# A change to a kernel

A Trainium2 kernel in raw Bass. Each change is traced through the code before it is run; then its result is given, and at the end why.

## The inputs

From the reference program:

~~~python
kernel_name = 'mk_seq_preln_d2_jaxref_r8_b31a83'
~~~

The reference program's inputs, by name, type and shape:

~~~text
L0_attn_x: float32 [16, 256, 128]
L0_attn_Wqkv: float32 [128, 384]
L0_attn_bqkv: float32 [384]
L0_attn_Wout: float32 [128, 128]
L0_attn_bout: float32 [128]
L0_ffn_wf: float32 [128, 128]
L0_ffn_uf: float32 [128, 128]
L0_ffn_bf: float32 [128]
L0_ffn_wi: float32 [128, 128]
L0_ffn_ui: float32 [128, 128]
L0_ffn_bi: float32 [128]
L0_ffn_wc: float32 [128, 128]
L0_ffn_uc: float32 [128, 128]
L0_ffn_bc: float32 [128]
L0_ffn_wo: float32 [128, 128]
L0_ffn_uo: float32 [128, 128]
L0_ffn_bo: float32 [128]
L0_ffn_in_c: float32 [128]
L1_attn_w_qkv: float32 [384, 128]
L1_attn_w_out: float32 [128, 128]
L1_ffn_Wr: float32 [128, 16]
L1_ffn_br: float32 [16]
L1_ffn_W1: float32 [16, 128, 256]
L1_ffn_b1: float32 [16, 256]
L1_ffn_W2: float32 [16, 256, 128]
L1_ffn_b2: float32 [16, 128]
~~~

## The kernel

This version passes the check below. Parts that the changes do not touch are left out, as marked.

~~~python
from contextlib import ExitStack
import concourse.bass as bass
from concourse import mybir
F32 = mybir.dt.float32
BF16 = mybir.dt.bfloat16
I32 = mybir.dt.int32
U32 = mybir.dt.uint32
ALU = mybir.AluOpType
ACT = mybir.ActivationFunctionType
AX = mybir.AxisListType
P = 128
B = 16
# ... lines 13 to 37 left out
class Signal:
    def __init__(self, nc, ctx, name, per=1):
        self.sem = ctx.enter_context(nc.semaphore(name))
        self.per = per
    def at(self, b, part=None):
        value = b * self.per + (self.per if part is None else part)
        assert not isinstance(value, int) or value > 0
        return value
    def due(self, b, part=None):
        value = b * self.per + (self.per if part is None else part)
        return not isinstance(value, int) or value > 0
def steady(eng, t):
    eng.nop(nofuse=True)
def both_tokens(X, b):
    return X[:, bass.ds(2 * b, TT), :].rearrange("p i d -> p d i")
# ... lines 53 to 62 left out
def identity(pool, t):
# ... lines 64 to 66 left out
    pool.affine_select(out=t["ident"][:, :], in_=t["ident"][:, :], compare_op=ALU.not_equal, fill=1.0, base=0, pattern=[[-1, P]],
                       channel_multiplier=1).then_inc(t["consts"].sem, 1)
def constants(pool, t, w):
# ... lines 70 to 80 left out
    for m in (w["region"], t["count"]):
        pool.iota(m[:, :], pattern=[[REGION, E]], base=0, channel_multiplier=0, allow_small_or_imprecise_dtypes=True)\
            .then_inc(t["count_set"].sem, 1)
    pool.wait_ge(t["const_steps"].sem, n)
    pool.affine_select(out=t["ident16"][:, :], in_=t["ident16"][:, :], compare_op=ALU.not_equal, fill=1.0, base=0, pattern=[[-1, P]],
                       channel_multiplier=1).then_inc(t["consts"].sem, 1)
    pool.affine_select(out=w["before"][:, :], in_=w["before"][:, :], compare_op=ALU.is_gt, fill=0.0, base=0,
                       pattern=[[1, P]], channel_multiplier=-1).then_inc(t["consts"].sem, 1)
    for step, (op, base, sign) in enumerate(((ALU.is_ge, 0, 1), (ALU.is_ge, HD - 1, -1))):
        m = w["kv_mask"][:, 0:D].rearrange("p (h d) -> p h d", d=HD)
        pool.affine_select(out=m, in_=m, compare_op=op, fill=0.0, base=base, pattern=[[-HD * sign, H], [0, HD]],
                           channel_multiplier=sign).then_inc(t["consts"].sem, 1)
        pool.affine_select(out=w["kv_mask"][:, D:D + H], in_=w["kv_mask"][:, D:D + H], compare_op=op, fill=0.0, base=base,
                           pattern=[[-HD * sign, H]], channel_multiplier=sign).then_inc(t["consts"].sem, 1)
        pool.wait_ge(t["consts"].sem, 5 + 2 * step)
def attention_and_recurrence(nc, ctx, t, out_dbg=None):
# ... lines 97 to 100 left out
    with ExitStack() as scope:
# ... lines 102 to 189 left out
        def active(n, lag):
            return not isinstance(n, int) or 0 <= n - lag < B
        def at(n, first):
            return isinstance(n, int) and n == first
# ... lines 194 to 196 left out
        def in_small(n, s):
            return s == SMALL or isinstance(n, int) and n < 3 and s % 2 == 1
# ... lines 199 to 204 left out
        def _(sp):
# ... lines 206 to 211 left out
            def iteration(n, r):
# ... lines 213 to 244 left out
                if active(n, -1):
                    b, q = n + 1, (r + 1) % RING
                    sp.wait_ge(parts_out.sem, parts_out.at(b))
                    if isinstance(n, int) and b < RING:
# ... lines 249 to 266 left out
        def _(pool):
# ... lines 268 to 276 left out
            def layer_norm(b, mv, root, dst, rt, nm):
# ... lines 278 to 280 left out
                pool.tensor_tensor(dst[:, :, :], X[:, bass.ds(2 * b, 2), :], wide(mv[:, :, 1]), ALU.subtract).then_inc(nm.sem, 1)
# ... lines 282 to 300 left out
            def iteration(n, r):
# ... lines 302 to 338 left out
                if active(n, 2):
# ... lines 340 to 345 left out
                    pool.tensor_tensor(xb[q][:, :, :], X[:, bass.ds(2 * b, 2), :],
# ... lines 347 to 358 left out
        def _(dve):
# ... lines 360 to 402 left out
            def iteration(n, r):
# ... lines 404 to 408 left out
                for s in range(8):
# ... lines 410 to 442 left out
                    if s == 6 and active(n, 3):
# ... lines 444 to 446 left out
                        dve.tensor_tensor(X[:, bass.ds(2 * b, 2), :], p_tok[:, 0:S].rearrange("p (i d) -> p i d", i=TT), xb[r][:, :, :], ALU.add)\
# ... lines 448 to 457 left out
        def _(act):
# ... lines 459 to 489 left out
            def iteration(n, r):
                for s in range(8):
# ... lines 492 to 509 left out
                    if s == 1 and active(n, 0):
# ... lines 511 to 513 left out
                        if isinstance(n, int) and n < RING:
# ... lines 515 to 566 left out
        def _(pe):
# ... lines 568 to 759 left out
            def iteration(n, r):
                if at(n, -1):
                    pe.wait_ge(consts.sem, 1)
                for _ in range(IDLE_IN_FILL.get(n, 0) if isinstance(n, int) else 0):
                    pe.matmul(p_exp[:, 0:P], ident[:, :], ident[:, :], start=True, stop=True)
                for s in range(8):
                    if active(n, 2):
                        if s == 0:
                            pe.wait_ge(maxrow_in.sem, maxrow_in.at(n - 2))
                        scores(n - 2, (r - 2) % RING, s)
                    b, q, u, on_now = unit_of(n, r, s)
                    if on_now:
                        bank_free(n, s, b, u)
                        if at(b, 0) and u == 0:
                            for _ in range(IDLE_IN_FILL[-1]):
                                pe.matmul(p_exp[:, 0:P], ident[:, :], ident[:, :], start=True, stop=True)
                        if u == 0:
                            pe.wait_ge(stack_in.sem, stack_in.at(b))
                            if isinstance(n, int) and n < RING:
                                pe.wait_ge(fill_set[q].sem, fill_set[q].at(0))
                        maxima(b, q, u, p_small if in_small(n, s) else p_max)
                    if s == 1 and active(n, 3):
                        weigh(n - 3, r, 6)
                        weigh(n - 3, r, 7)
                    for u in WEIGHED_IN.get(s, ()) if active(n, 2) else ():
                        weigh(n - 2, (r - 2) % RING, u)
                    if s % 2 == 0:
                        whole_array(n, r, s)
            pipeline(pe, iteration)
E = 16
HID = 256
TOP = 2
TOKENS = B * S
REGION = TOKENS + P
TILES = 80
MOST_TILES = (TOP * TOKENS + E * (P - 1)) // P
ROW = D + 2
NOWHERE = 4 * TOKENS
PAIR = 2
STORED = 3
Z2 = 3 * D
PACK = 4
PLAN_STEPS = 18
# ... lines 803 to 812 stand in the diff
EXPERT = HID + 2 + 2 * D
EXPERT_ROW = EXPERT + D // 2
def linear_attention_and_routing(nc, ctx, t):
    def sig(name, per=1):
        return Signal(nc, ctx, name, per)
    with ExitStack() as scope:
        def psum(name, cols=512):
            return scope.enter_context(nc.psum_tensor(name, [P, cols], F32))
        def tmp(name, shape, dt=F32):
            return scope.enter_context(nc.sbuf_tensor(name, shape, dt))
        X, XN2T, state, ident = t["X"], t["XN2T"], t["state"], t["ident"]
        w = t["w2"]
        count = t["count"]
        disp = t["disp"]
        uoh = tmp("uoh", [P, D])
        KVones = [tmp(f"KVones_{r}", [P, TT, D + H]) for r in range(PAIR)]
        hT = [tmp(f"hT_{r}", [P, S]) for r in range(PAIR)]
        mv = [tmp(f"mv_{r}", [P, 2 * TT, 3]) for r in range(PAIR)]
        roots = tmp("roots", [P, B + 3, 3, 2 * TT])
        root = [roots[:, m, :, :] for m in range(B + 3)]
        t["roots"] = roots
        xn3 = [tmp(f"xn3_{r}", [P, TT, D]) for r in range(PAIR)]
        xn3T = [tmp(f"xn3T_{r}", [P, S]) for r in range(PAIR)]
        t1, t2 = tmp("t1", [P, TT, 2 * D]), tmp("t2", [P, TT, 2 * D])
        rot = [tmp(f"rot_{r}", [P, TT, 2 * D]) for r in range(PAIR)]
        ex, rl = tmp("ex", [P, TT, 2 * D]), tmp("rl", [P, TT, 2 * D])
        feat = [tmp(f"feat_{r}", [P, TT, 2 * D]) for r in range(PAIR)]
        KVm = tmp("KVm", [P, D + H])
        qfT = tmp("qfT", [P, S])
        den, on3, on3T = tmp("den", [P, TT, H]), tmp("on3", [P, TT, D]), tmp("on3T", [P, S])
        pay = [tmp(f"pay_{r}", [P, TOP, TT, ROW]) for r in range(STORED)]
        xn4T = tmp("xn4T", [P, S])
        ids = tmp("ids", [P, B, TOP, TT], I32)
        logits, odds, z = tmp("logits", [P, TT, E]), tmp("odds", [P, TOP, TT]), tmp("z", [P, TT])
        best = tmp("best", [P, TT, 8])
# ... lines 848 to 851 left out
        pos = [tmp(f"pos_{r}", [P, TT, TOP], U32) for r in range(STORED)]
# ... lines 853 to 867 left out
        sent = [sig(f"sent{q}", 16 * TT * TOP) for q in range(STORED)]
        t["pos_s"], t["sent"], t["rank_p"], t["nm4"] = pos_s, sent, rank_p, nm4
# ... lines 870 to 875 left out
        tablef = [tmp("tablef0", [1, 2, EARLY + PACK]), tmp("tablef1", [1, 2, TILES - EARLY + PACK])]
# ... lines 877 to 880 left out
        table = t["table"]
        ends, ends_s, pads = tmp("ends", [1, E], I32), sig("ends_s"), sig("pads", 16 * E)
        t["ends"], t["ends_s"], t["pads"] = ends, ends_s, pads
# ... lines 884 to 886 left out
        def active(n, lag):
            return not isinstance(n, int) or 0 <= n - lag < B
        def at(n, first):
            return isinstance(n, int) and n == first
# ... lines 891 to 909 left out
            then(dve.tensor_scalar(counti[:, :], full[:, :], more, least, ALU.add, ALU.max))
            then(dve.tensor_scalar(counti[:, :], counti[:, :], 7, None, ALU.logical_shift_right))
            then(dve.tensor_copy(tiles[0][:, lead:], counti[:, :]))
        def add_up(then, dve):
            for j, s in enumerate((1, 2, 4, 8)):
                a, b = tiles[j % 2], tiles[(j + 1) % 2]
                then(dve.tensor_tensor(b[:, lead:], a[:, lead:], a[:, lead - s:lead - s + E], ALU.add))
        def place_tiles(then, dve, at, step):
            if step == 0:
                then(dve.tensor_scalar(passed[:, 1:], tiles[0][:, lead:], w["iota_t"][:, 0:1], None, ALU.is_le))
            if step == 1:
                then(dve.tensor_reduce(at[:, 0:1], passed[:, 1:], AX.X, ALU.add))
            if step == 2:
                then(dve.tensor_tensor(which[:, :], passed[:, 0:E], passed[:, 1:], ALU.subtract))
            if step == 3:
                then(dve.tensor_tensor(which[:, :], which[:, :], offset[:, :], ALU.mult))
            if step == 4:
                then(dve.tensor_reduce(prevt[:, :], which[:, :], AX.X, ALU.add))
            if step == 5:
                then(dve.scalar_tensor_tensor(out=at[:, 1:2], in0=at[:, 0:1], scalar=float(STRIDE), in1=prevt[:, :], op0=ALU.mult, op1=ALU.add))
            if step == 6:
                then(dve.tensor_scalar(at[:, 1:2], at[:, 1:2], w["iota_t"][:, 0:1], float(E * STRIDE), ALU.add, ALU.min))
            if step == 7:
                then(dve.tensor_scalar(at[:, 0:1], at[:, 0:1], float(E - 1), None, ALU.min))
        def pack_table(dve, i, n):
            tf, mark = tablef[i], row_s[i].sem
            dve.memset(tf[:, :, n:n + PACK], 0.0).then_inc(mark, 1)
            dve.wait_ge(table_p[i].sem, table_p[i].at(0))
            dve.tensor_copy(tf[:, 0:2, 0:n], p_h[0:1, 0:2 * n].rearrange("p (a t) -> p a t", a=2)).then_inc(mark, 1)
            for j, (ahead, n_tiles) in enumerate(((1, n + 2), (2, n))):
                dve.wait_ge(mark, 2 + j)
                dve.scalar_tensor_tensor(out=tf[:, 0, 0:n_tiles], in0=tf[:, 0, ahead:n_tiles + ahead], scalar=float(E ** ahead),
                                         in1=tf[:, 0, 0:n_tiles], op0=ALU.mult, op1=ALU.add).then_inc(mark, 1)
            dve.scalar_tensor_tensor(out=tf[:, 1, 0:n], in0=tf[:, 1, 1:n + 1], scalar=float(1 << PLACE_BITS),
                                     in1=tf[:, 1, 0:n], op0=ALU.mult, op1=ALU.add).then_inc(mark, 1)
            dve.wait_ge(mark, 5)
            dve.tensor_copy(tablei[:, :, i * EARLY:i * EARLY + n], tf[:, :, 0:n]).then_inc(table.sem, 1)
        def plan_early(dve, then, n, site):
            step = (n - EARLY_OF - 5) * SITES + site
            if step == 0:
                dve.wait_ge(pos_s.sem, pos_s.at(EARLY_OF - 1, 1))
                dve.wait_ge(zeros_set.sem, zeros_set.at(0))
                then(dve.tensor_tensor(full[:, :], place[(EARLY_OF - 1) % PAIR][:, TT, :], w["region"][:, :], ALU.subtract))
            if step == 1:
                then(dve.tensor_scalar(counti[:, :], full[:, :], 0.0, 0.0, ALU.add, ALU.max))
            if step == 2:
                then(dve.tensor_scalar(counti[:, :], counti[:, :], 7, None, ALU.logical_shift_right))
            if step == 3:
                then(dve.tensor_copy(tiles[0][:, lead:], counti[:, :]))
            if 4 <= step < 8:
                a, b, s = tiles[step % 2], tiles[(step + 1) % 2], 1 << step - 4
                then(dve.tensor_tensor(b[:, lead:], a[:, lead:], a[:, lead - s:lead - s + E], ALU.add))
            if step == 8:
                then(dve.tensor_scalar(capped[:, :], tiles[0][:, lead - 1:], float(EARLY), None, ALU.min))
            if step == 9:
                then(dve.tensor_scalar(offset[:, :], tiles[0][:, lead - 1:lead - 1 + E], -1.0, None, ALU.mult))
            if 10 <= step < 18:
                place_tiles(then, dve, here[0], step - 10)
            if step == 18:
                then(dve.tensor_tensor(taken[:, :], capped[:, 1:], capped[:, 0:E], ALU.subtract))
        def plan_rest(dve, then, half):
            if half == 0:
                dve.wait_ge(pos_s.sem, pos_s.at(B - 1, 1))
                dve.tensor_copy(ends[:, :], counts[0:1, :]).then_inc(ends_s.sem, 1)
                count_tiles(then, dve, counts, float(P - 1), float(P))
                then(dve.tensor_tensor(tiles[0][:, lead:], tiles[0][:, lead:], taken[:, :], ALU.subtract))
                add_up(then, dve)
            if half == 1:
                then(dve.tensor_tensor(offset[:, :], taken[:, :], tiles[0][:, lead - 1:lead - 1 + E], ALU.subtract))
                for step in range(8):
                    place_tiles(then, dve, here[1], step)
        def rest_planner(dve):
            then = stepper(dve, plan)
            return lambda half: plan_rest(dve, then, half)
        def rest_turned(pe):
            pe.wait_ge(plan.sem, plan.at(0, PLAN_STEPS))
            pe.wait_ge(row_s[0].sem, row_s[0].at(0, 2))
            table_turned(pe, 1, TILES - EARLY)
# ... lines 988 to 1007 left out
        def _(sp):
            sp.dma_start(w["b_all"][:, :], t["b2_dram"][0]).then_inc(w["biases_in"].sem, 16)
            for dst, src in t["w3_loads"]:
                sp.dma_start(dst, src).then_inc(w["loaded3"].sem, 16)
            sp.wait_ge(fill_set.sem, fill_set.at(0))
            sp.dma_start(disp[E * REGION:E * REGION + P, :], w["fill"][:, 0, :]).then_inc(w["loaded3"].sem, 16)
            sp.wait_ge(bsplit.sem, bsplit.at(0))
            for i in range(PARTS):
                sp.dma_start(w["bp"][i:i + 1, :, :].bitcast(BF16), bparts[:, i, :]).then_inc(w["loaded3"].sem, 16)
            then["sp"](sp)
        @block.gpsimd
        def _(pool):
# ... lines 1020 to 1027 left out
            pool.memset(w["fill"][:, :, 0:D + 1], 0.0).then_inc(fill_set.sem, 1)
            pool.memset(w["fill"][:, :, D + 1:ROW].bitcast(I32), NOWHERE).then_inc(fill_set.sem, 1)
# ... lines 1030 to 1035 left out
            pool.tensor_copy(bparts[:, 1, :], brest[:, :]).then_inc(bsplit.sem, 1)
            pool.wait_ge(bsplit.sem, bsplit.at(0, 4))
            pool.tensor_tensor(brest[:, :], brest[:, :], bparts[:, 1, :], ALU.subtract).then_inc(bsplit.sem, 1)
            pool.wait_ge(bsplit.sem, bsplit.at(0, 5))
            pool.tensor_copy(bparts[:, 2, :], brest[:, :]).then_inc(bsplit.sem, 1)
            def scatter(b, i, k):
                q = b % STORED
                pool.indirect_dma_start(out=disp, out_offset=bass.IndirectOffsetOnAxis(ap=pos[q][:, i, k:k + 1], axis=0),
                                        in_=pay[q][:, k, i, :], in_offset=None).then_inc(sent[q].sem, 16)
            def root_power(m, q):
                if not (active(m, 0) or active(m, 3)):
                    return
                pool.wait_ge(var_s.sem, var_s.at(m))
                pool.tensor_tensor(root[m][:, 0, :], root[m][:, 2, :], t["power"][:, :], ALU.pow).then_inc(power_s.sem, 1)
            def iteration(n, r):
                o = 1 - r
                root_power(n, r)
                if active(n, 5):
                    b = n - 5
                    pool.wait_ge(pos_s.sem, pos_s.at(b))
                    pool.wait_ge(ids_up.sem, ids_up.at(b))
                    for i in range(TT):
                        for k in range(TOP):
                            scatter(b, i, k)
            pipeline(pool, iteration, 5)
            then["pool"](pool)
        @block.vector
        def _(dve):
            def root_shift(m):
                if not (active(m, 0) or active(m, 3)):
                    return
                dve.wait_ge(power_s.sem, power_s.at(m))
                dve.scalar_tensor_tensor(out=root[m][:, 1, :], in0=mv[m % PAIR][:, :, 1], scalar=-1.0, in1=root[m][:, 0, :],
                                         op0=ALU.mult, op1=ALU.mult).then_inc(shift_s.sem, 1)
            def wide(ap, shape):
                return ap.broadcast_to(shape)
            early_step, early_ready = spaced(dve, early)
            def site(n, s):
                if 0 <= (n - EARLY_OF - 5) * SITES + s < EARLY_STEPS:
                    early_ready()
                    plan_early(dve, early_step, n, s)
            def iteration(n, r):
                outs = p_kvo[:, :].rearrange("p (i c) -> p i c", i=TT)
                if at(n, 0):
                    dve.wait_ge(w["loaded"].sem, w["loaded"].at(0))
                    dve.tensor_scalar(uoh[:, :], w["uo"][:, :], 0.5, None, ALU.mult).then_inc(mv_set.sem, 1)
                    for q in range(PAIR):
                        dve.memset(mv[q][:, :, :], 1.0).then_inc(mv_set.sem, 1)
                        dve.memset(sel[q][:, :, :].bitcast(F32), 0.0).then_inc(mv_set.sem, 1)
                    dve.wait_ge(mv_set.sem, 1 + 2 * PAIR)
                if active(n, 3):
                    b = n - 3
                    dve.wait_ge(el_s.sem, el_s.at(b))
                    if qfT_p.due(b - PAIR):
                        dve.wait_ge(qfT_p.sem, qfT_p.at(b - PAIR))
                    if kv_p.due(b - PAIR):
                        dve.wait_ge(kv_p.sem, kv_p.at(b - PAIR))
                    dve.scalar_tensor_tensor(out=feat[b % PAIR][:, :, :], in0=ex[:, :, :], scalar=1.0, in1=rl[:, :, :], op0=ALU.min, op1=ALU.add)\
                        .then_inc(feat_s.sem, 1)
                site(n, 0)
                if active(n, 6):
                    b = n - 6
                    dve.wait_ge(pos_s.sem, pos_s.at(b, 3))
                    with nc.allow_low_precision(reason="one term of each sum is not zero, and it is a whole number"):
                        dve.tensor_reduce(pos[b % STORED][:, :, :], mine[:, :, :, :], AX.X, ALU.add).then_inc(pos_s.sem, 1)
                if active(n, 2):
                    b = n - 2
                    dve.wait_ge(qkv_p.sem, qkv_p.at(b))
                    if rot_s.due(b - 1):
                        dve.wait_ge(rot_s.sem, rot_s.at(b - 1))
                    qkp = p_qkv[:, :].rearrange("p (i c) -> p i c", i=TT)[:, :, 0:2 * D]
                    halves = [x.rearrange("p i (g a d) -> p i g a d", a=2, d=HD // 2) for x in (qkp, t2[:, :, :], w["sinf"][:, :, :])]
                    dve.tensor_tensor(t1[:, :, :], qkp, w["cosf"][:, :, :], ALU.mult).then_inc(t_s.sem, 1)
                    dve.tensor_tensor(halves[1][:, :, :, 1, :], halves[0][:, :, :, 0, :], halves[2][:, :, :, 1, :], ALU.mult)\
                        .then_inc(t_s.sem, 1)
                site(n, 1)
                if active(n, 3):
                    b = n - 3
                    dve.wait_ge(kv_p.sem, kv_p.at(b))
                    if o_p.due(b - 1):
                        dve.wait_ge(o_p.sem, o_p.at(b - 1))
                    dve.tensor_tensor(KVm[:, :], p_kvo[:, 0:D + H], w["kv_mask"][:, :], ALU.mult).then_inc(kv_s.sem, 1)
                if active(n, 2):
                    dve.tensor_tensor(halves[1][:, :, :, 0, :], halves[0][:, :, :, 1, :], halves[2][:, :, :, 0, :], ALU.mult)\
                        .then_inc(t_s.sem, 1)
                root_shift(n - 1)
                if active(n, 0):
                    b = n
# ... lines 1124 to 1130 stand in the diff
                if active(n, 5):
                    b = n - 5
                    dve.wait_ge(lg_p.sem, lg_p.at(b))
                    dve.tensor_tensor(logits[:, :, :], p_r[:, 0:TT * E].rearrange("p (i e) -> p i e", i=TT),
                                      wide(w["br"][:, :].rearrange("p (o e) -> p o e", o=1), [P, TT, E]), ALU.add).then_inc(lg_s.sem, 1)
                site(n, 2)
                if active(n, 3):
                    b = n - 3
                    dve.wait_ge(o_p.sem, o_p.at(b))
                    dve.reciprocal(den[:, :, :], outs[:, :, D:D + H]).then_inc(o_s.sem, 1)
                if active(n, 5):
                    b = n - 5
                    dve.wait_ge(lg_s.sem, lg_s.at(b))
                    if odds_s.due(b - 1):
# ... lines 1145 to 1150 stand in the diff
                        dve.wait_ge(onT3_p.sem, onT3_p.at(b - 1))
                    dve.wait_ge(o_s.sem, o_s.at(b, 1))
                    dve.scalar_tensor_tensor(out=on3[:, :, :].rearrange("p i (h d) -> p i h d", d=HD),
                                             in0=wide(den[:, :, :].rearrange("p i (h o) -> p i h o", o=1), [P, TT, H, HD]), scalar=1e6,
                                             in1=outs[:, :, 0:D].rearrange("p i (h d) -> p i h d", d=HD), op0=ALU.min, op1=ALU.mult).then_inc(o_s.sem, 1)
                if active(n, 5):
                    b = n - 5
# ... lines 1158 to 1164 stand in the diff
                    if el_s.due(b - PAIR):
                        dve.wait_ge(el_s.sem, el_s.at(b - PAIR))
                    dve.tensor_tensor(rot[b % PAIR][:, :, :], t1[:, :, :], t2[:, :, :], ALU.add).then_inc(rot_s.sem, 1)
                if active(n, 5):
                    b = n - 5
                    dve.wait_ge(top_s.sem, top_s.at(b))
# ... lines 1171 to 1177 stand in the diff
                        dve.memset(odds[:, 0, :], 1.0).then_inc(mv_set.sem, 1)
                        dve.wait_ge(mv_set.sem, 2 * PAIR + 2)
                    dve.wait_ge(odds_s.sem, odds_s.at(b))
                    dve.tensor_tensor(z[:, :], odds[:, 0, :], odds[:, 1, :], ALU.add).then_inc(pay_s.sem, 1)
                if active(n, 0):
                    b = n
                    dve.wait_ge(x2_s.sem, x2_s.at(b))
                    if shift_s.due(b - PAIR):
                        dve.wait_ge(shift_s.sem, shift_s.at(b - PAIR))
                    dve.bn_stats(mv[b % PAIR][:, 0:TT, :], both_tokens(X, b)).then_inc(st3.sem, 1)
                if active(n, 5):
                    b = n - 5
                    dve.wait_ge(hot_s.sem, hot_s.at(b))
                    if rank_p.due(b - PAIR):
                        dve.wait_ge(rank_p.sem, rank_p.at(b - PAIR))
                    dve.tensor_tensor(sel[b % PAIR][:, 1:1 + TT, :], hot[b % PAIR][:, :, 0, :], hot[b % PAIR][:, :, 1, :], ALU.add).then_inc(sel_s.sem, 1)
                if active(n, 5):
# ... lines 1195 to 1201 stand in the diff
                    dve.wait_ge(nm3.sem, nm3.at(b))
                    dve.tensor_tensor(X[:, bass.ds(2 * b, 2), :], p_u[:, 0:S].rearrange("p (i d) -> p i d", i=TT), X[:, bass.ds(2 * b, 2), :], ALU.add)\
                        .then_inc(x3_s.sem, 1)
                if active(n, 5):
                    b = n - 5
                    dve.wait_ge(rank_p.sem, rank_p.at(b))
                    if at(b, 0):
                        dve.wait_ge(t["count_set"].sem, 2)
                    ranks = p_r[:, 64:64 + (TT + 1) * E].rearrange("p (i e) -> p i e", i=TT + 1)
                    taken = place[(b - 1) % PAIR][:, TT, :] if b else count[:, :]
                    if b:
                        dve.wait_ge(pos_s.sem, pos_s.at(b - 1, 1))
                    dve.tensor_tensor(place[b % PAIR][:, :, :], ranks, wide(taken.rearrange("p (o e) -> p o e", o=1), [P, TT + 1, E]), ALU.add)\
                        .then_inc(pos_s.sem, 1)
                if active(n, 5):
                    b = n - 5
                    dve.wait_ge(pay_s.sem, pay_s.at(b))
                    dve.wait_ge(nm4.sem, nm4.at(b))
                    if b >= STORED:
# ... lines 1221 to 1232 stand in the diff
                    dve.tensor_tensor(mine[:, :, :, :], hot[b % PAIR][:, :, :, :],
                                      wide(place[b % PAIR][:, 0:TT, :].rearrange("p i (o e) -> p i o e", o=1), [P, TT, TOP, E]), ALU.mult).then_inc(pos_s.sem, 1)
                if active(n, 0) or active(n, 3):
                    if active(n, 0):
                        dve.wait_ge(st3.sem, st3.at(n))
# ... lines 1238 to 1244 stand in the diff
        @block.scalar
        def _(act):
            def iteration(n, r):
                if active(n, 6):
                    b = n - 6
                    if b >= STORED:
                        act.wait_ge(sent[b % STORED].sem, sent[b % STORED].at(b // STORED - 1))
                    act.activation(pay[b % STORED][:, :, :, D + 1].bitcast(I32), ids[:, b, :, :], ACT.Copy).then_inc(ids_up.sem, 1)
                    act.wait_ge(shift_s.sem, shift_s.at(b + 3))
                    for i in range(TT):
                        act.activation(pay[b % STORED][:, :, i, 0:D], X[:, bass.ds(2 * b + i, 1), :].broadcast_to([P, TOP, D]), ACT.Identity,
                                       bias=root[b + 3][:, 1, TT + i:TT + i + 1], scale=root[b + 3][:, 0, TT + i:TT + i + 1]).then_inc(nm4.sem, 1)
                if active(n, 1):
                    b = n - 1
                    act.wait_ge(z_p.sem, z_p.at(b))
                    if hT_p.due(b - PAIR):
                        act.wait_ge(hT_p.sem, hT_p.at(b - PAIR))
                    act.activation(hT[b % PAIR][:, :], p_h[:, 0:S], ACT.Tanh, bias=w["bo"][:, 0:1]).then_inc(h_s.sem, 1)
                if active(n, 6):
                    b = n - 6
                    act.wait_ge(x4T_p.sem, x4T_p.at(b))
                    if lg_p.due(b - 1):
                        act.wait_ge(lg_p.sem, lg_p.at(b - 1))
                    act.activation(xn4T[:, :], p_tb[:, 0:S], ACT.Copy).then_inc(x4T_s.sem, 1)
                if active(n, 4):
                    b = n - 4
                    act.wait_ge(qfT_p.sem, qfT_p.at(b))
                    if o_p.due(b - 1):
                        act.wait_ge(o_p.sem, o_p.at(b - 1))
                    act.activation(qfT[:, :], p_ta[:, 0:S], ACT.Copy).then_inc(qfT_s.sem, 1)
                if active(n, 3):
                    b = n - 3
                    act.wait_ge(qkv_p.sem, qkv_p.at(b))
                    act.wait_ge(t_s.sem, t_s.at(b))
                    if kv_p.due(b - PAIR):
# ... lines 1280 to 1321 left out
            act.activation(warm[:, :], w["fill"][:, 0, 0:1], ACT.Gelu)
            then["act"](act)
        @block.tensor
        def _(pe):
# ... lines 1326 to 1332 left out
            def iteration(n, r):
# ... lines 1334 to 1359 left out
                if active(n, 6):
# ... lines 1361 to 1366 left out
                    turn(p_tb, pay[b % STORED][:, 0, :, :]).then_inc(x4T_p.sem, 1)
# ... lines 1368 to 1392 left out
                    for i in range(TT):
                        mm = pe.matmul(p_r[:, i * E:(i + 1) * E], xn4T[:, i * P:(i + 1) * P], w["Wr"][:, :], start=True, stop=True)
                    mm.then_inc(lg_p.sem, 1)
                    if b >= B - 2:
                        pe.wait_ge(o_s.sem, o_s.at(B - 1))
                        for _ in range(IDLE_IN_DRAIN):
                            pe.matmul(p_kvo[:, 0:P], ident[:, :], ident[:, :], start=True, stop=True)
                if active(n, 4):
                    b = n - 4
                    pe.wait_ge(qfT_s.sem, qfT_s.at(b))
                    pe.wait_ge(kv_s.sem, kv_s.at(b))
                    for i in range(TT):
                        mm = pe.matmul(p_kvo[:, i * S:i * S + D + H], qfT[:, i * P:(i + 1) * P], KVm[:, :], start=True, stop=True)
                    mm.then_inc(o_p.sem, 1)
                if active(n, 0):
                    b = n
                    if x2_s.due(b - 1):
                        pe.wait_ge(x2_s.sem, x2_s.at(b - 1))
                    pe.matmul(p_h[:, 0:S], w["wo"][:, :], XN2T[:, b, :], start=True, stop=False)
                    if at(b, 0):
                        pe.wait_ge(mv_set.sem, 1)
                    pe.matmul(p_h[:, 0:S], uoh[:, :], state[:, :], start=False, stop=True).then_inc(z_p.sem, 1)
                if active(n, 4):
                    b = n - 4
                    pe.wait_ge(o_s.sem, o_s.at(b))
                    if active(n, 6):
                        pe.wait_ge(x4T_s.sem, x4T_s.at(b - 2))
                    elif onT3_s.due(b - 1):
                        pe.wait_ge(onT3_s.sem, onT3_s.at(b - 1))
                    turn(p_tb, on3).then_inc(onT3_p.sem, 1)
                if active(n, 2):
                    b = n - 2
                    pe.wait_ge(nm3.sem, nm3.at(b))
                    if active(n, 4):
                        pe.wait_ge(qfT_s.sem, qfT_s.at(b - 2))
# ... lines 1428 to 1434 stand in the diff
            pipeline(pe, iteration, 7)
            then["pe"](pe)
def experts(nc, ctx, scope, t, banks, before):
    def sig(name, per=1):
        return Signal(nc, ctx, name, per)
    def tmp(name, shape, dt=F32):
        return scope.enter_context(nc.sbuf_tensor(name, shape, dt))
    w, X, ident, disp, back = t["w2"], t["X"], t["ident"], t["disp"], t["back"]
    count = t["count"]
    NP = TILES // 2
    tablei = t["tablei"]
    rows = [tmp(f"rows{r}", [P, 2, ROW]) for r in range(R3)]
    xT = [t["XN2T"][:, r, :] for r in range(R3)]
    own = [tmp(f"own{r}", [P, 2, EXPERT_ROW]) for r in range(R3)]
    own_b2 = [own[r][:, :, EXPERT:EXPERT_ROW].bitcast(BF16) for r in range(R3)]
    hid = [tmp(f"hid{r}", [P, 2, 2, P]) for r in range(R3)]
    y = [t["XN2T"][:, R3 + r, :].rearrange("p (h d) -> p h d", h=2) for r in range(R3)]
    NB = 4
    yb = [own[i][:, :, :].rearrange("p h c -> p (h c)")[:, 0:NB * TOP * D].rearrange("p (n c) -> p n c", n=NB) for i in range(2 * B // NB)]
    p_x, p_hid, p_y = banks
    def tiles_of(i):
        return MOST_TILES - 2 * i if isinstance(i, int) and 2 * i + 2 > MOST_TILES else 2
    table = t["table"]
    rows_in = [sig(f"rows_in{i}", 32) for i in range(R3)]
    x_p, x_s, w_s, hid_p, hid_s, y_p, y_s = (sig(name, 2) for name in ("x_p", "x_s", "w_s", "hid_p", "hid_s", "y_p", "y_s"))
    yout = [sig(f"yout{i}", 32) for i in range(R3)]
    last_rows = [16 * sum(tiles_of(k * R3 + r) for k in range(NP // R3)) for r in range(R3)]
    sum_s, out_done = sig("sum_s", 2), sig("out_done")
    every_bit, bits_set = tmp("every_bit", [P, 1], I32), sig("bits_set")
    gain_s, kept_s = sig("gain_s"), sig("kept_s", TT)
    gain, shift = t["roots"][:, 3:B + 3, 0, TT:2 * TT], t["roots"][:, 3:B + 3, 1, TT:2 * TT]
    def pipeline(eng, step, deepest=2):
        for k in range(2):
            for r in range(R3):
                step(k * R3 + r, k, r)
        with eng.Fori(2, NP // R3 - 1, 1) as k:
            for r in range(R3):
                step(k * R3 + r, k, r)
        for r in range(R3):
            step(NP - R3 + r, NP // R3 - 1, r)
        for r in range(deepest):
            step(None, NP // R3, r)
    def behind(i, k, r, lag):
        last = i is None
        i = NP + r if last else i
        if isinstance(i, int) and (i < lag or i - lag >= NP):
            return []
        return [(i - lag, (r - lag) % R3, k if r >= lag else k - 1)]
    def experts_of(eng, held, j, r):
        if r % 2 == 0 or not held:
            held["step"], held["word"] = r, eng.value_load(tablei[0:1, 0, bass.ds(2 * j, 1)], min_val=0, max_val=E ** PACK - 1)
        return [(held["word"] >> 4 * (2 * (r - held["step"]) + h)) & (E - 1) for h in range(2)]
    held_by_dve = {}
    def expert_pool(pool):
        def step(i, k, r):
            if i is None:
                return
            pool.wait_ge(y_s.sem, y_s.at(i))
            steady(pool, t)
            for h in range(tiles_of(i)):
                pool.indirect_dma_start(out=back, out_offset=bass.IndirectOffsetOnAxis(ap=rows[r][:, h, D + 1:ROW].bitcast(U32), axis=0), in_=y[r][:, h, :],
                                        in_offset=None, bounds_check=TOP * TOKENS - 1, oob_is_err=False).then_inc(yout[r].sem, 16)
        pipeline(pool, step)
    def expert_sp(sp):
        sp.wait_ge(table.sem, 1)
        def step(i, k, r):
            if i is None:
                return
# ... lines 1503 to 1520 stand in the diff
            for h in range(tiles_of(i)):
# ... lines 1522 to 1527 stand in the diff
        bv = back.rearrange("(p n k) d -> p n (k d)", p=P, k=TOP)
        ov = t["out"].rearrange("(b p i) d -> p b (i d)", p=P, i=TT)
        for c in range(2 * B // NB):
            sp.dma_start(yb[c][:, :, :], bv[:, c * NB:(c + 1) * NB, :]).then_inc(rows_in[c].sem, 16)
        for c in range(2 * B // NB):
            sp.wait_ge(sum_s.sem, sum_s.at(c))
            sp.dma_start(ov[:, c * NB // TT:(c + 1) * NB // TT, :], X[:, c * NB:(c + 1) * NB, :].rearrange("p (b i) d -> p b (i d)", i=TT)).then_inc(out_done.sem, 16)
        sp.wait_ge(out_done.sem, 16 * (2 * B // NB))
    def set_bits(dve):
        dve.memset(every_bit[:, :], -1).then_inc(bits_set.sem, 1)
    def copy_own(dve, i, k, r):
        if isinstance(i, int) and i == 0:
            dve.wait_ge(bits_set.sem, bits_set.at(0))
            dve.wait_ge(table.sem, 1)
            dve.wait_ge(w["loaded3"].sem, w["loaded3"].at(0))
        if isinstance(i, int) and i == R3:
            dve.wait_ge(table.sem, 2)
        es = experts_of(dve, held_by_dve, i, r)
        if y_p.due(i - R3):
            dve.wait_ge(y_p.sem, y_p.at(i - R3))
        for h in range(tiles_of(i)):
            theirs = w["expert"][:, bass.ds(es[h], 1), :].rearrange("p o c -> p (o c)").bitcast(I32)
            done = dve.tensor_scalar(own[r][:, h, :].bitcast(I32), theirs, every_bit[:, 0:1], None, ALU.bitwise_and)
        done.then_inc(w_s.sem, 2)
    def expert_dve(dve):
        for i in range(1, COPIED):
            copy_own(dve, i, 0, i)
        rest = before["rest"](dve)
        rest(0)
        before["dve"](dve)
        def step(i, k, r):
            if i is not None and not (isinstance(i, int) and i <= COPIED):
                copy_own(dve, i, k, r)
            for j, q, kq in behind(i, k, r, 4):
# ... lines 1562 to 1567 left out
            if isinstance(i, int) and i == COPIED:
                rest(1)
                copy_own(dve, i, k, r)
            if isinstance(i, int) and i == COPIED + 1:
                before["pack"](dve, 1, TILES - EARLY)
            if isinstance(i, int) and R3 <= i < 2 * R3:
                normalized_kept(2 * (i - R3))
                normalized_kept(2 * (i - R3) + 1)
# ... lines 1576 to 1591 left out
    def expert_act(act):
        def turned(i, k, r):
            if i is not None:
                act.wait_ge(x_p.sem, x_p.at(i))
                if y_p.due(i - R3):
                    act.wait_ge(y_p.sem, y_p.at(i - R3))
                act.activation(xT[r][:, 0:tiles_of(i) * P], p_x[r % 2][:, 0:tiles_of(i) * P], ACT.Copy).then_inc(x_s.sem, 2)
        def hidden(i, k, r):
            for j, q, _ in behind(i, k, r, 1):
                act.wait_ge(hid_p.sem, hid_p.at(j))
                act.wait_ge(w_s.sem, w_s.at(j))
                if y_p.due(j - R3):
                    act.wait_ge(y_p.sem, y_p.at(j - R3))
# ... lines 1605 to 1613 left out
    def expert_pe(pe):
        before["pe"](pe)
        pe.wait_ge(w["loaded3"].sem, w["loaded3"].at(0))
        pe.wait_ge(table.sem, 1)
# ... lines 1618 to 1645 left out
        def outputs(i, k, r):
            for j, q, _ in behind(i, k, r, 2):
                if y_s.due(j - 4):
                    pe.wait_ge(y_s.sem, y_s.at(j - 4))
                if isinstance(j, int) and j == 2:
# ... lines 1651 to 1655 left out
        def step(i, k, r):
            if isinstance(i, int) and i == COPIED:
# ... lines 1658 to 1664 left out
def program(nc, x, Wqkv, bqk, bv, Wout, bout, gates_w, gates_u, gates_b, in_c, wo, uo, bo, Wqkv2, Wout2, Wr, br, W1, W2, b2, cosf, sinf, out):
    with ExitStack() as ctx:
# ... lines 1667 to 1674 left out
        t["disp"] = nc.dram_tensor("disp", [E * REGION + P, ROW], F32).ap()
        t["back"] = nc.dram_tensor("back", [TOP * TOKENS, D], F32).ap()
        t["count"], t["power"] = sb("count", [P, E]), sb("power", [P, 2 * TT])
        w = t["w2"] = dict(wo=sb("wo", [P, D]), uo=sb("uo", [P, D]), bo=sb("bo2", [P, 1]), Wqkv2=sb("Wqkv2", [P, 3 * D]),
                           Wout2=sb("Wout2", [P, D]), Wr=sb("Wr", [P, E]), br=sb("br", [P, E]), cosf=sb("cosf", [P, TT, 2 * D]),
                           sinf=sb("sinf", [P, TT, 2 * D]), kv_mask=sb("kv_mask", [P, D + H]),
                           before=sb("before", [P, P], BF16), ones16=sb("ones16", [P, P], BF16), iota_e=sb("iota_e", [P, E]),
                           iota_t=sb("iota_t", [P, 1]), region=sb("region", [P, E]), one_row=sb("one_row", [1, P]),
                           loaded=Signal(nc, ctx, "loaded", 16 * 11), loaded3=Signal(nc, ctx, "loaded3", 16 * 6), biases_in=Signal(nc, ctx, "biases_in", 16))
# ... lines 1684 to 1691 left out
        t["tablei"], t["table"] = sb("tablei", [1, 2, TILES], I32), Signal(nc, ctx, "table")
        attention_and_recurrence(nc, ctx, t)
        w.update(expert=sb("expert", [P, E, EXPERT_ROW]), b_all=sb("b_all", [E, D]),
                 fill=sb("fill", [P, 1, ROW]))
# ... lines 1696 to 1699 left out
def kernel(**inputs):
# ... lines 1701 to 1710 left out
    table = lambda a: np.ascontiguousarray(a.reshape(TT, P, 2 * D).transpose(1, 0, 2)).astype(np.float32)
    b1 = g["L1_ffn_b1"].reshape(E, 2, P).transpose(2, 0, 1)
    laid = {
# ... lines 1714 to 1726 left out
        "cosf": table(full(cos, cos)), "sinf": table(full(-sin, sin)),
# ... lines 1728 to 1738 left out
~~~

## The check

Each version is built for the chip and then run in the instruction-level simulator with its race detector on. The run must end, and the outputs must be finite and agree with the reference within bounds. A version can fail by a data race, a semaphore race, a deadlock, NaN or inf, wrong values, a read of memory that it has not written, or a refusal by the build. The simulator fills memory that was never written with NaN and refuses most reads of bytes that still belong to an earlier tile. The race detector takes semaphore waits and drains, with what follows from them, as order. Queue order serves between TensorE's matmuls and transposes, except in the row-tile case below; on another engine it does not order a compute instruction's write after an earlier compute instruction's read, whatever the distance. It also counts as data races, when nothing orders them, two engines on one PSUM bank and 32-partition quadrant, reads included; two matmuls from different row tiles of one tiling mode into one bank and quadrant; and two Pool instructions in which different Q7 cores both read or both write the same 16 partitions, the cores being counted from each operand's start partition. A wait on an engine's compute instruction covers its earlier compute instructions. Most reads of SBUF or PSUM bytes last written under another tensor's name are refused, padding included.

## Change 1, to the kernel above

~~~diff
--- before.py
+++ after.py
@@ -803,10 +803,11 @@
 STRIDE = REGION // P
 PLACE_BITS = 10
 EARLY_STEPS = 19
-SITES = 8
+SITES = 10
 R3 = 8
-EARLY = 2 * R3
-EARLY_OF = 10
+EARLY = 4 * R3
+EARLY_OF = 12
+EARLY_ENDS = 8
 COPIED = 4
 IDLE_IN_DRAIN = 3
 assert (EARLY_OF * S * TOP - E * (P - 1)) // P >= EARLY
@@ -1124,7 +1125,7 @@
                     dve.wait_ge(hT_p.sem, hT_p.at(b))
                     dve.tensor_tensor(X[:, bass.ds(2 * b, 2), :], p_h[:, 0:S].rearrange("p (i d) -> p i d", i=TT), X[:, bass.ds(2 * b, 2), :], ALU.add)\
                         .then_inc(x2_s.sem, 1)
-                if n == EARLY_OF + 9:
+                if n == EARLY_OF + 7:
                     pack_table(dve, 0, EARLY)
                 if n == B + 4:
                     then["own"](dve, 0)
@@ -1145,6 +1146,7 @@
                         dve.wait_ge(odds_s.sem, odds_s.at(b - 1))
                     for i in range(TT):
                         dve.max(best[:, i, :], logits[:, i, :]).then_inc(top_s.sem, 1)
+                site(n, 3)
                 if active(n, 3):
                     b = n - 3
                     if onT3_p.due(b - 1):
@@ -1158,7 +1160,7 @@
                     for i in range(TT):
                         dve.wait_ge(top_s.sem, top_s.at(b, 1 + i))
                         dve.max_index(where[:, i, :], best[:, i, :], logits[:, i, :]).then_inc(top_s.sem, 1)
-                site(n, 3)
+                site(n, 4)
                 if active(n, 2):
                     b = n - 2
                     dve.wait_ge(t_s.sem, t_s.at(b))
@@ -1171,7 +1173,7 @@
                     dve.tensor_tensor(hot[b % PAIR][:, :, :, :], wide(w["iota_e"][:, :].rearrange("p (a o e) -> p a o e", a=1, o=1), [P, TT, TOP, E]),
                                       wide(where[:, :, 0:TOP].rearrange("p i (k o) -> p i k o", o=1), [P, TT, TOP, E]), ALU.is_equal)\
                         .then_inc(hot_s.sem, 1)
-                site(n, 4)
+                site(n, 5)
                 if active(n, 5):
                     b = n - 5
                     if at(b, 0):
@@ -1195,7 +1197,7 @@
                     b = n - 5
                     dve.wait_ge(pay_s.sem, pay_s.at(b, 1))
                     dve.reciprocal(z[:, :], z[:, :]).then_inc(pay_s.sem, 1)
-                site(n, 5)
+                site(n, 6)
                 if active(n, 3):
                     b = n - 3
                     dve.wait_ge(u_p.sem, u_p.at(b))
@@ -1221,12 +1223,13 @@
                         dve.wait_ge(sent[b % STORED].sem, sent[b % STORED].at(b // STORED - 1))
                     dve.tensor_tensor(pay[b % STORED][:, :, :, D], odds[:, :, :],
                                       wide(z[:, :].rearrange("p (o i) -> p o i", o=1), [P, TOP, TT]), ALU.mult).then_inc(pos_s.sem, 1)
-                site(n, 6)
+                site(n, 7)
                 if active(n, 3):
                     b = n - 3
                     dve.wait_ge(x3_s.sem, x3_s.at(b))
                     dve.wait_ge(shift_s.sem, shift_s.at(b + 1))
                     dve.bn_stats(mv[(b + 3) % PAIR][:, TT:2 * TT, :], both_tokens(X, b)).then_inc(st4.sem, 1)
+                site(n, 8)
                 if active(n, 5):
                     b = n - 5
                     dve.wait_ge(pos_s.sem, pos_s.at(b, 1))
@@ -1238,7 +1241,7 @@
                     if active(n, 3):
                         dve.wait_ge(st4.sem, st4.at(n - 3))
                     dve.tensor_scalar(root[n][:, 2, :], mv[n % PAIR][:, :, 2], 1.0 / D, EPS, ALU.mult, ALU.add).then_inc(var_s.sem, 1)
-                site(n, 7)
+                site(n, 9)
             then["bits"](dve)
             pipeline(dve, iteration, 6)
             then["dve"](dve)
@@ -1428,7 +1431,7 @@
                     elif x3T_s.due(b - 1):
                         pe.wait_ge(x3T_s.sem, x3T_s.at(b - 1))
                     turn(p_ta, xn3[b % PAIR]).then_inc(x3T_p.sem, 1)
-                if n == EARLY_OF + 9:
+                if n == EARLY_OF + 7:
                     pe.wait_ge(early.sem, early.at(0, EARLY_STEPS))
                     pe.wait_ge(x2_s.sem, x2_s.at(B - 1))
                     table_turned(pe, 0, EARLY)
@@ -1503,18 +1506,7 @@
             if isinstance(i, int) and i == 0:
                 for q in range(STORED):
                     sp.wait_ge(t["sent"][q].sem, t["sent"][q].at((EARLY_OF - 1 - q) // STORED))
-            if isinstance(i, int) and i == R3:
-                sp.wait_ge(w["loaded3"].sem, w["loaded3"].at(0))
-                sp.wait_ge(t["ends_s"].sem, t["ends_s"].at(0))
-                for e in range(E):
-                    end = sp.value_load(t["ends"][0:1, e:e + 1], min_val=0, max_val=E * REGION - P)
-                    sp.dma_start(disp[bass.ds(end, P), :], w["fill"][:, 0, :]).then_inc(t["pads"].sem, 16)
-                sp.wait_ge(table.sem, 2)
             word = sp.value_load(tablei[0:1, 1, bass.ds(2 * i, 1)], min_val=0, max_val=(1 << 2 * PLACE_BITS) - 1)
-            if isinstance(i, int) and i == R3:
-                sp.wait_ge(t["pads"].sem, t["pads"].at(0))
-                for q in range(STORED):
-                    sp.wait_ge(t["sent"][q].sem, t["sent"][q].at((B - 1 - q) // STORED))
             if yout[r].due(k - 1):
                 sp.wait_ge(yout[r].sem, yout[r].at(k - 1))
                 steady(sp, t)
@@ -1522,6 +1514,21 @@
                 at = nc.s_assert_within((word >> PLACE_BITS * h) & ((1 << PLACE_BITS) - 1), 0, E * STRIDE,
                                         skip_runtime_bounds_check_because="plan_tiles clamps every place to E * STRIDE") * P
                 sp.dma_start(rows[r][:, h, :], disp[bass.ds(at, P), :]).then_inc(rows_in[r].sem, 16)
+            if isinstance(i, int) and i == R3 - 1:
+                sp.wait_ge(w["loaded3"].sem, w["loaded3"].at(0))
+                sp.wait_ge(t["ends_s"].sem, t["ends_s"].at(0))
+                for e in range(EARLY_ENDS):
+                    pad(e)
+            if isinstance(i, int) and R3 <= i < 2 * R3:
+                pad(EARLY_ENDS + i - R3)
+            if isinstance(i, int) and i == 2 * R3 - 1:
+                sp.wait_ge(t["pads"].sem, t["pads"].at(0))
+                sp.wait_ge(table.sem, 2)
+                for q in range(STORED):
+                    sp.wait_ge(t["sent"][q].sem, t["sent"][q].at((B - 1 - q) // STORED))
+        def pad(e):
+            end = sp.value_load(t["ends"][0:1, e:e + 1], min_val=0, max_val=E * REGION - P)
+            sp.dma_start(disp[bass.ds(end, P), :], w["fill"][:, 0, :]).then_inc(t["pads"].sem, 16)
         pipeline(sp, step)
         for r in range(R3):
             sp.wait_ge(yout[r].sem, yout[r].at(NP // R3 - 1, 16 * tiles_of(NP - R3 + r)))
~~~

### Trace

1. The hunks in order.
- Constants: `SITES` 8 to 10, `EARLY` 16 to 32 tiles, `EARLY_OF` 10 to 12 batches, new `EARLY_ENDS` = 8. They size `tablef0`, `tablef1`, the halves of `tablei` and the `p_h` columns in `pack_table`.
- DVE: `pack_table(dve, 0, EARLY)` at `n == EARLY_OF + 7`.
- DVE: sites renumbered 0 to 9, with new calls after `dve.max` and after the `st4` `bn_stats`.
- PE: `table_turned(pe, 0, EARLY)` at `EARLY_OF + 7`.
- SP: the block at `i == R3` (pads, `table`, `pads` and `sent` waits) is removed. Pads 0 to 7 go after the reads of i = 7, pads 8 to 15 after those of i = 8 to 15, and the waits after those of i = 15. `pad(e)` is a local function.

2. Constants. With TT = 2 and P = 128, S = 256. The assertion gives (12·256·2 − 16·127)//128 = 4112//128 = 32, and 32 >= 32 holds. `MOST_TILES` = (8192 + 2032)//128 = 79, so at most 47 tiles remain for `TILES - EARLY` = 48. `tablef0` is 2·36 and `tablef1` 2·52 floats, 176 together; before it was 2·20 + 2·68 = 176. SBUF does not grow through them. In `p_h` the early half takes 64 columns and the rest 96, both inside a 512-column fp32 bank.

3. Plan schedule. The step is (n − 17)·10 + s. n = 17 runs steps 0 to 9 at sites 0 to 9; n = 18 runs steps 10 to 18 at sites 0 to 8; `site(18, 9)` gives 19 and is skipped. All 19 steps run once, in order, ahead of n = 19. In the text the calls stand in the order 0, 1, ..., 9, so no step overtakes another. The PE's `early.at(0, EARLY_STEPS)` can therefore be met. The bodies of `spaced` and `table_turned` are left out; each step is still preceded by `early_ready()`.

4. Is the right count read, and is it still there? Step 0 reads `place[(EARLY_OF - 1) % PAIR][:, TT, :]` = `place[1]`, after `pos_s.at(EARLY_OF - 1, 1)`. Batch 11 writes `place[1]` at n = 16, so the producer precedes the wait on DVE. Batch 12 writes `place[0]` at n = 17. Batch 13 overwrites `place[1]` late in n = 18. Queue order alone would not order that write after step 0's read. Step 1 consumes `full`, which step 0 writes, and runs at `site(17, 1)` after `early_ready()`. If that call waits for the earlier step, the read is covered an iteration early; its body is not printed, but the printed dependence of step 1 on step 0 needs the same wait.

5. Do the new site positions disturb neighbours? `site(n, 3)` stands between `dve.max` and the `on3` block, `site(n, 8)` between `bn_stats` and the `mine` block. The plan writes `full`, `counti`, `tiles`, `capped`, `offset`, `passed`, `which`, `prevt`, `here[0]` and `taken`; none is an operand of these neighbours. The local `taken` in `iteration` belongs to another scope than the one `plan_early` uses. The operands are SBUF tiles on DVE, as its instructions allow.

6. Turning and packing. 12 + 7 = 19, as 10 + 9 was. Steps now end at n = 18 instead of n = 17, still an iteration earlier. Can PE and DVE wait on each other? At n = 19 DVE waits on `table_p[0]`, PE on `early` at 19 and `x2_s.at(B - 1)`. DVE issued the last plan step in n = 18 and the last x2 step at n = 15. DVE needs no site beyond its pack for PE to reach the turn. In the same iteration PE asks `o_s.at(15)`, which DVE produced at n = 18. No cycle appears.

7. Contents of the early table. Cumulative full tiles are capped at 32 and at least 32 exist, so slots 0 to 31 all hold full tiles. Row 0 packs four experts: word 28 covers tiles 28 to 31, so i = 14 and 15 read one complete word. Row 1's word 30 covers 30 and 31; position 32 comes from the zeroed `tf[:, :, n:n + PACK]`. The rest is written to `tablei` at 32:80, so i = 16 starts exactly at the second half. Place values reach 16·33 = 528, below 1024.

8. Early reads of `disp`. SP at i = 0 waits `sent[q].at((EARLY_OF - 1 - q) // STORED)`: q = 0 gives 11//3 = 3 (batch 9), q = 1 gives 10//3 = 3 (batch 10), q = 2 gives 9//3 = 3 (batch 11). Each is 64·4 = 256. Could batch 12 on `sent[0]` fill this count before batch 9 has landed? ACT waits `sent[b % STORED].at(b // STORED - 1)` before it refills `pay`, so batch 12's scatter follows batch 9's completion. The Trainium skill's warning about two DMAs in flight sharing a semaphore is thereby met. All rows of tiles 0 to 31 have landed.

9. Does i = 8 to 15 need the removed waits? They now read early tiles only, so neither `table` at 2, the pads nor later batches are needed. Batches 12 to 15 write positions past the counts of batch 11, disjoint from the early full tiles.

10. Pads. `pad` is defined before `pipeline(sp, step)` is called, so the name resolves. i = 0 to 15 are Python integers from the first two trips of `pipeline`; inside `Fori`, `isinstance` is false. i = 7 issues e = 0 to 7; i = 8 to 15 issue e = 8 to 15: 16 DMAs, 256 counts, equal to `pads.at(0)` with per 16·E. At i = 15 `pad(15)` precedes the wait. `ends` is written in `plan_rest` half 0 before `ends_s`, and SP waits `ends_s` at i = 7 before its first `value_load`. `loaded3` is waited there too; `fill` stays source-only.

11. Can a pad overlap an early read in flight? It covers end to end + 128 of an expert region, where end is the count after batch 15. Early full tiles lie below the count after batch 11, which is no larger. Last region: the maximum is `E * REGION - P`, inside the tensor. Scattered rows lie below end. The accesses are disjoint in real addresses.

12. Rest reads. i = 16 is the first trip of `Fori` (k = 2, r = 0). Before it SP has waited `pads`, `table.sem` at 2 and `sent` for batches 15, 13 and 14 through (15 − q)//3 = 5, 4, 4. The wait on `table` precedes the `value_load` of `tablei` at 32.

13. Deadlock in the expert phase? SP at i = 7 needs `ends_s`, which DVE gives in `rest(0)` after copies 1 to 3, whose inputs need no later SP step. SP at i = 8 needs `yout[0].at(0)`, from pair 0, whose rows are already loaded. `table` reaches 2 in DVE's `pack` at step 5, after PE's turn at step `COPIED` = 4; both need only pairs below 8. DVE's own `table` wait at i = 8 follows that pack. SP at i = 15 waits on work that does not need i = 16. No cycle closes.

14. Weighing. No fault was found. The riskiest new access is the read of `disp` for i = 8 to 15 while later scatters and pads are in flight; the `sent` waits at i = 0 together with the 32 full tiles guaranteed by the assertion close it, and step 12's waits close the rest. The remaining doubt is in the left-out bodies of `spaced` and `table_turned`. The forecast is a pass.

Verdict before the run: it passes the check (chance of passing: 86 in 100).

### Result

The version deadlocked.

~~~text
DeadlockException: Deadlock detected!
simulate(): machine quiescent with 6 timeline(s) still parked — deadlock:
  Core 0: DVE waits for PE, PE waits for DVE.
  The program has branches, so an instruction said to be still to come may never run.
  Core 0: DVE is stuck at I-8288 (EventSemaphore, just before kernel.py:1205): u_p (Sem195) is 15 and must be >= 16. PE I-11264 (Matmult, kernel.py:1343) would add 1, but comes 5 instructions after I-11258, where PE is stuck.
  Core 0: PE is stuck at I-11258 (EventSemaphore, just before kernel.py:991): early (Sem213) is 17 and must be >= 19. DVE I-8298 (TensorScalarPtr, kernel.py:934) would add 1, but comes 6 instructions after I-8288, where DVE is stuck; 1 more instruction would add to it.
  Core 0: SP is stuck at I-5357 (EventSemaphore, just before kernel.py:1509): table (Sem107) is 0 and must be >= 1. DVE I-8321 (TensorCopy, kernel.py:947) would add 1, but comes 19 instructions after I-8288, where DVE is stuck; 1 more instruction would add to it.
  Core 0: PL is stuck at I-6922 (TensorTensor, kernel.py:1050): var_s (Sem178) is 18 and must be >= 19. DVE I-8307 (TensorScalarPtr, kernel.py:1243) would add 1, but comes 11 instructions after I-8288, where DVE is stuck.
  Core 0: ACT is stuck at I-10096 (EventSemaphore, just before kernel.py:1271): x4T_p (Sem200) is 14 and must be >= 15. PE I-11273 (Matmult, kernel.py:1334) would add 1, but comes 12 instructions after I-11258, where PE is stuck; 1 more instruction would add to it.
~~~

## Trying a fix

PE waits for `early` >= 19 with 17 there; DVE waits for `u_p` >= 16 with 15 there. DVE is at n = 18, b = 15, past `site(18, 6)`; steps 17 and 18 stand at `site(18, 7)` and `site(18, 8)`, behind that wait. PE is in the turn that closes its n = 19. Its `u_p` increment for batch 15 comes five instructions later, likely early in n = 20, where x4T batch 14 also stands. Formerly step 18 was at `site(17, 2)`, before this wait; the change to `SITES` and `EARLY_OF` put it behind, while `EARLY_OF + 7` kept the turn at 19. The turn has to follow the PE work that DVE n = 18 consumes, so PE n = 20 is its place. The pack must move along, because DVE n = 19 must not wait for a turn behind work it feeds.

~~~diff
--- before.py
+++ after.py
@@ -1126,5 +1126,5 @@
                     dve.tensor_tensor(X[:, bass.ds(2 * b, 2), :], p_h[:, 0:S].rearrange("p (i d) -> p i d", i=TT), X[:, bass.ds(2 * b, 2), :], ALU.add)\
                         .then_inc(x2_s.sem, 1)
-                if n == EARLY_OF + 7:
+                if n == EARLY_OF + 8:
                     pack_table(dve, 0, EARLY)
                 if n == B + 4:
@@ -1432,5 +1432,5 @@
                         pe.wait_ge(x3T_s.sem, x3T_s.at(b - 1))
                     turn(p_ta, xn3[b % PAIR]).then_inc(x3T_p.sem, 1)
-                if n == EARLY_OF + 7:
+                if n == EARLY_OF + 8:
                     pe.wait_ge(early.sem, early.at(0, EARLY_STEPS))
                     pe.wait_ge(x2_s.sem, x2_s.at(B - 1))
~~~

PE now issues `u_p` for batch 15 before the turn; with lags of at most 7, `rank_p` for batch 13 also comes by n = 20, so DVE can finish step 18. The pack moves to n = 20 = B + 4 but stands before `then["own"]`, whose `table` wait it feeds. `p_h` has no later printed batch user. The risk is a left-out wait, or a race in the changed expert reads that the deadlock hid; a pass is likely. Chance of passing: 85 in 100.

The patched version passed the check.

The run confirms that turning and packing at `EARLY_OF + 8` cures the deadlock; the patched version was not run on a chip. The 32-tile table stays, but turn and pack stand one iteration later. Neither move was tested alone. "The pack must move along" is not shown: no printed wait makes PE n = 20 need DVE n = 19. "Lags of at most 7" for `rank_p` guessed at left-out lines.

## Why change 1 failed

The rule is that each queue meets its waits in program order, so an awaited increment must not stand behind a wait that the waiting engine feeds later. It follows from the code and the message. Before the change, the last plan step stood ahead of DVE's whole n = 18, which protected the turn. A chip would hang too: the Trainium skill's page on debugging hangs lists unsatisfiable semaphore waits as a cause.

The trace in hindsight. Step 6 went wrong: "DVE issued the last plan step in n = 18" took steps 17 and 18 as already issued, and its close, "No cycle appears", is false. Its sentence that DVE needs no site beyond its pack is true, since all 19 steps stand ahead of the pack, but it leaves out the wait among them. It treated n = 18 on DVE as an iteration ahead of n = 19 on PE, and tested only the pack's iteration and the `x2_s` and `o_s` waits. Step 3's "can therefore be met" counted the steps without the waits between them either.

The printed code allowed the test. The `u_p.at(b)` wait stands between `site(n, 6)` and `site(n, 7)`. PE turns `on3` of batch 15 at n = 19 (`active(n, 4)`), and from there to the end of the iteration no matmul adds to `u_p`. By the names, that product needs the turned `on3`, so for batch 15 it had to follow the table turn of n = 19. The patched version puts the table turn after it. Step 14's doubt about `spaced` and `table_turned` pointed elsewhere. Step 13 looked for cycles only in the expert phase.

To carry over. When planning steps are moved within a software pipeline whose engines run the same batch at different lags, place the last step against every wait ahead of it, and check that the engine awaiting that step does not owe one of those waits, directly or through another engine, later in its own queue.
